# A change to a kernel

A Trainium2 kernel in Tile for eight cores. Each change is traced through the code before it is run; then its result is given, and at the end why.

## The inputs

From the reference program:

~~~python
kernel_name = 'mk_adaln_ffn_d1_seqx_r4_5651e8'
_drawn_inputs = setup_float32
def setup_float32(seed: int=0):
    np.random.seed(seed)
    _w = jnp.asarray
    def _rec_inputs():
        import jax
        import jax.numpy as jnp
        _rk = jax.random.key(0)
        x = 7.22e-05 + 1 * jax.random.normal(jax.random.fold_in(_rk, 1), (8, 512, 256), jnp.float32)
        _lenS = 512 - jax.random.randint(jax.random.fold_in(_rk, 7), (8,), 0, max(1, 512 // 4) + 1, jnp.int32)
        _lenS2 = 512 - jax.random.randint(jax.random.fold_in(_rk, 8), (8,), 0, max(1, 512 // 4) + 1, jnp.int32)
        cond_2048 = 0.997298 + 0.498944 * jax.random.normal(jax.random.fold_in(_rk, 11), (8, 512), jnp.float32)
        return (x, cond_2048)
    x, cond_2048 = _rec_inputs()
    def _L0_cond_setup():
        import jax, jax.numpy as jnp
        import numpy as np
        EPS_IN = 1e-05
        EPS_DM = 1e-08
        def _dcoef(weight, style):
            return jax.lax.rsqrt(jnp.einsum('oi,bi->bo', jnp.square(weight), jnp.square(style)) + EPS_DM)
        key = jax.random.key(0)
        ks = jax.random.split(key, 7)
        B, S, H = (8, 256, 256)
        lim = 1.0 / np.sqrt(H)
        u = lambda k, shp: jax.random.uniform(k, shp, jnp.float32, -lim, lim)
        return {'x': jax.random.normal(ks[0], (B, S, H), jnp.float32), 'q_weight': u(ks[1], (H, H)), 'k_weight': u(ks[2], (H, H)), 'v_weight': u(ks[3], (H, H)), 'w_weight': u(ks[4], (H, H)), 'u_weight': u(ks[5], (H, H)), 'styles': jax.random.normal(ks[6], (B, 2 * H), jnp.float32) * 0.5 + 1.0, 'num_heads': 16}
    _L0_cond_all = _L0_cond_setup()
    _L0_cond_in = {k: v for k, v in _L0_cond_all.items() if k in ('q_weight', 'k_weight', 'v_weight', 'w_weight', 'u_weight')}
    del _L0_cond_all
    def _L0_ffn_setup():
        import jax, jax.numpy as jnp
        import numpy as np
        INT8_MAX = 127.0
        def _absmax_scale(x, axes):
            amax = jnp.max(jnp.abs(x), axis=axes, keepdims=True)
            return jnp.maximum(amax, 1e-12) / INT8_MAX
        key = jax.random.key(0)
        k1, k2 = jax.random.split(key)
        lhs = jax.random.normal(k1, (4, 2048, 256), dtype=jnp.float32)
        rhs = jax.random.normal(k2, (256, 256), dtype=jnp.float32)
        return {'lhs': lhs, 'rhs': rhs}
    _L0_ffn_all = _L0_ffn_setup()
    _L0_ffn_in = {k: v for k, v in _L0_ffn_all.items() if k in ('rhs',)}
    del _L0_ffn_all
    return {'x': x, 'cond_2048': cond_2048, 'L0_cond_q_weight': _L0_cond_in['q_weight'], 'L0_cond_k_weight': _L0_cond_in['k_weight'], 'L0_cond_v_weight': _L0_cond_in['v_weight'], 'L0_cond_w_weight': _L0_cond_in['w_weight'], 'L0_cond_u_weight': _L0_cond_in['u_weight'], 'L0_ffn_rhs': _L0_ffn_in['rhs']}
def setup_float32(seed=0):
    import zlib
    import numpy as np
    out = dict(_drawn_inputs(seed))
    spreads = {}
    factors = {}
    for name, (base, spread) in spreads.items():
        noise = np.random.default_rng([zlib.crc32(name.encode()), seed]).standard_normal(out[name].shape)
        drawn = base * np.exp(spread * noise) if base else spread * noise
        out[name] = jnp.asarray(drawn.astype(out[name].dtype))
    for name, factor in factors.items():
        out[name] = (out[name] * factor).astype(out[name].dtype)
    return out
def setup_inputs():
    return {k: jnp.asarray(v).astype(jnp.bfloat16) for k, v in setup_float32(0).items()}
~~~

## The kernel

This version passes the check below.

~~~python
from concourse import bass, mybir
from concourse.libnrt import (
    PhysicalAddress,
    get_dma_mask_from_physical,
    logical_to_physical_core_id,
)
BF = mybir.dt.bfloat16
F16 = mybir.dt.float16
F32 = mybir.dt.float32
I32 = mybir.dt.int32
ACT = mybir.ActivationFunctionType
ALU = mybir.AluOpType
AX = mybir.AxisListType
ENG = mybir.EngineType
GROUP = [list(range(8))]
SAFE = 64.0
def input_shard_spec():
    ranks = ("core_a", "core_b", "hbm")
    return {"x": (ranks, None, None), "cond_2048": (ranks, None)}
def _core0_of(arm):
    first = arm.logical - arm.logical % 8
    return logical_to_physical_core_id(first, arm.node_id_4, trn_type="TRN2")
def kernel(tc, ins, outs):
    nc = tc.nc
    V, S, T, G = nc.vector, nc.scalar, nc.tensor, nc.gpsimd
    x_in, cond = ins["x"], ins["cond_2048"]
    out = outs[0]
    with (
        tc.sbuf_pool(name="sb", bufs=1) as sb,
        tc.tile_pool(name="work", bufs=2) as wk,
        tc.tile_pool(name="ps", bufs=2, space=bass.MemoryType.PSUM) as ps,
    ):
        every = sb.tile([128, 8, 4, 256], BF, name="every")
        o_all = sb.tile([128, 4, 256], BF, name="o_all")
        with tc.collective(replica_groups=GROUP, shared_outs=[every[:]], sems=5) as cc:
            with tc.manual_schedule():
                _compute(tc, ins, sb, wk, ps, o_all)
            _deliver(tc, cc, every, o_all, out)
def _deliver(tc, cc, every, o_all, out):
    nc = tc.nc
    out_v = out.rearrange("r (p j) n -> p r j n", j=4)
    parts = [(slice(0, 128), j) for j in range(3)] + [(slice(0, 64), 3), (slice(64, 128), 3)]
    for arm in tc.SwitchCoreId([ENG.Pool, ENG.SP], n=256):
        rank = arm.logical % 8
        dst = _core0_of(arm)
        if rank == 0:
            inc = 0
            for r in range(1, 8):
                src = logical_to_physical_core_id(arm.logical + r, arm.node_id_4, trn_type="TRN2")
                inc += bin(get_dma_mask_from_physical(src, dst)).count("1")
            cc.wait_entry_barrier(synchronizes=[every[:]])
            for i, (rows, j) in enumerate(parts):
                if rows.start == 0:
                    nc.sync.dma_start(out=out_v[:, 0, j, :], in_=o_all[:, j, :])
                cc.wait_inc(cc.sems[i], inc, acquire=[every[rows, :, j, :]])
                nc.sync.dma_start(out=out_v[rows, 1:8, j, :], in_=every[rows, 1:8, j, :])
        else:
            pa = PhysicalAddress.from_phys(dst, node_id=arm.node_id_4)
            for i, (rows, j) in enumerate(parts):
                cc.remote_dma(
                    every[rows, rank, j, :], o_all[rows, j, :], remote_sem=cc.sems[i], pid=pa.pnc,
                    routing_id=pa.rid, dma_engine_mask=get_dma_mask_from_physical(int(arm) % 128, dst),
                )
def _compute(tc, ins, sb, wk, ps, o_all):
    nc = tc.nc
    V, S, T, G = nc.vector, nc.scalar, nc.tensor, nc.gpsimd
    x_in, cond = ins["x"], ins["cond_2048"]
    turn = [0]
    def bank(shape, dt, name, tag="m"):
        if tag == "m":
            turn[0] ^= 1
            tag = "m%d" % turn[0]
        return ps.tile(shape, dt, name=name, tag=tag, bufs=3 if tag == "s" else 1)
    x = sb.tile([128, 4, 256], BF, name="x")
    sB = sb.tile([128, 512], BF, name="sB")
    x_v = x_in[0].rearrange("(p j) h -> p j h", j=4)
    w = {n: sb.tile([128, 2, 256], BF, name="w_" + n) for n in "qkvwu"}
    rhs = sb.tile([128, 2, 256], BF, name="rhs")
    def load_w(eng, n):
        eng.dma_start(out=w[n][:], in_=ins["L0_cond_%s_weight" % n].rearrange("(c p) h -> p c h", p=128))
    nc.sync.dma_start(out=x[:, 0:2, :], in_=x_v[:, 0:2, :])
    nc.scalar.dma_start(out=sB[:], in_=cond[0, :].partition_broadcast(128))
    load_w(nc.scalar, "q")
    load_w(nc.sync, "k")
    nc.sync.dma_start(out=x[:, 2:4, :], in_=x_v[:, 2:4, :])
    for n in "vwu":
        load_w(nc.sync, n)
    nc.sync.dma_start(out=rhs[:], in_=ins["L0_ffn_rhs"].rearrange("(c p) n -> p c n", p=128))
    S.preload_act_table_set("natural_log_exp_and_others")
    zero = sb.tile([128, 512], BF, name="zero")
    V.memset(zero[:], 0.0)
    ident = sb.tile([128, 128], BF, name="ident")
    G.affine_select(
        out=ident[:], in_=zero[:, 0:128], compare_op=ALU.not_equal, fill=1.0, base=0,
        pattern=[[-1, 128]], channel_multiplier=1,
    )
    ones = sb.tile([128, 2, 32], BF, name="ones")
    V.memset(ones[:], 0.0)
    V.memset(ones[:, 0, 0:16], 1.0)
    V.memset(ones[:, 1, 16:32], 1.0)
    e5 = sb.tile([128, 1], F32, name="e5")
    V.memset(e5[:], 1e-5)
    e8 = sb.tile([128, 1], F32, name="e8")
    V.memset(e8[:], 1e-8)
    wqk = sb.tile([128, 2, 2, 512], BF, name="wqk")
    wqk2 = sb.tile([128, 2, 2, 512], BF, name="wqk2")
    vaug = sb.tile([128, 4, 16, 32], BF, name="vaug")
    V.memset(wqk[:], 0.0)
    G.memset(wqk2[:, 1], 0.0)
    G.memset(vaug[:, 0], 1.0)
    kone = sb.tile([128, 1], F32, name="kone")
    V.memset(kone[:], 0.0)
    blk = sb.tile([128, 32], BF, name="blk")
    V.memset(blk[:], 1.0)
    V.memset(wqk2[:, 0], 0.0)
    identh = sb.tile([128, 128], F16, name="identh")
    def block_columns():
        G.affine_select(out=blk[:], in_=blk[:], compare_op=ALU.is_ge, fill=0.0, base=0, pattern=[[-32, 32]], channel_multiplier=1)
        G.affine_select(out=blk[:], in_=blk[:], compare_op=ALU.is_ge, fill=0.0, base=15, pattern=[[32, 32]], channel_multiplier=-1)
    def late_constants():
        G.tensor_copy(identh[:], ident[:])
        for j in range(4):
            G.affine_select(
                out=kone[:], in_=kone[:], compare_op=ALU.not_equal, fill=1.0,
                base=-(32 * j + 16), pattern=[[0, 1]], channel_multiplier=1,
            )
    def hold(wp, n, cols=256):
        for _ in range(n):
            T.matmul(wp[:, 0:cols], zero[:, 0:128], zero[:, 0:cols])
    def spin(n, cols=512):
        hold(bank([128, 512], F32, "wp"), n, cols)
    spin(6)
    scol_p = bank([128, 4], F32, "scol_p")
    for i in range(4):
        T.matmul(scol_p[:, i : i + 1], sB[0:1, i * 128 : (i + 1) * 128], ones[0:1, 0, 0:1])
    scol = sb.tile([128, 4], F32, name="scol")
    scol2 = sb.tile([128, 2], BF, name="scol2")
    S.copy(scol[:], scol_p[:])
    S.activation(scol2[:], scol_p[:, 0:2], ACT.Square)
    xs = sb.tile([128, 4, 256], BF, name="xs")
    st = sb.tile([128, 4, 6], F32, name="st")
    mv = sb.tile([128, 4, 2], F32, name="mv")
    rstd = sb.tile([128, 4], F32, name="rstd")
    xn = sb.tile([128, 4, 256], BF, name="xn")
    xT = sb.tile([128, 2, 512], BF, name="xT")
    def style_x(j, eng):
        eng.tensor_tensor(xs[:, j, :], x[:, j, :], sB[:, 0:256], ALU.mult)
    def stats(j):
        V.bn_stats(st[:, j, :], xs[:, j, :])
    def aggregate(h):
        for j in (2 * h, 2 * h + 1):
            V.bn_aggr(mv[:, j, :], st[:, j, :])
    def root_ln(h):
        s = slice(2 * h, 2 * h + 2)
        S.activation(rstd[:, s], mv[:, s, 1], ACT.Ln, bias=e5[:])
    def root_exp(h):
        s = slice(2 * h, 2 * h + 2)
        S.activation(rstd[:, s], rstd[:, s], ACT.Exp, scale=-0.5)
    def scale_x(j):
        V.tensor_scalar(xn[:, j, :], xs[:, j, :], mv[:, j, 0:1], rstd[:, j : j + 1], ALU.subtract, ALU.mult)
    style_x(1, G)
    style_x(0, V)
    stats(0)
    stats(1)
    aggregate(0)
    for j in (2, 3):
        style_x(j, G)
    G.memset(vaug[:, 1:4], 1.0)
    block_columns()
    def spread(ap, e):
        return ap.rearrange("p c (o j e d) -> p (c o) j e d", o=2, j=4, e=2)[:, :, :, e, :]
    def slots(ap, e):
        return ap.rearrange("p c (o e j s) -> p (c o) e j s", o=2, e=2, j=4)[:, :, e, :, 0:16]
    def flip_w(src, name, tag="m"):
        p_ = bank([128, 2, 256], BF, name, tag)
        for oc in range(2):
            for c in range(2):
                T.transpose(p_[:, c, oc * 128 : (oc + 1) * 128], src[:, oc, c * 128 : (c + 1) * 128], ident[:])
        return p_
    wt = {}
    for i, nm in ((1, "k"), (0, "q")):
        wt[i] = flip_w(w[nm], "wqk_p", "s")
    dqk = sb.tile([128, 4, 2], F32, name="dqk")
    def demod_qk(gs):
        d_p = bank([128, 4, 2], F32, "d_p")
        for g in gs:
            for i in range(2):
                for c in range(2):
                    T.matmul(
                        d_p[:, g, i : i + 1], wqk2[:, i, c, g * 128 : (g + 1) * 128],
                        scol2[:, c : c + 1], start=(c == 0), stop=(c == 1),
                    )
        gs = slice(gs[0], gs[-1] + 1)
        return d_p[:, gs, :], dqk[:, gs, :]
    def copy_q(e):
        S.copy(slots(wqk[:, 0], e), spread(wt[0][:], e))
    def square_q(e):
        S.activation(slots(wqk2[:, 0], e), spread(wt[0][:], e), ACT.Square)
    def square_k(e):
        V.tensor_tensor(slots(wqk2[:, 1], e), slots(wqk[:, 1], e), slots(wqk[:, 1], e), ALU.mult)
    for e in range(2):
        V.tensor_copy(slots(wqk[:, 1], e), spread(wt[1][:], e))
    root_ln(0)
    root_exp(0)
    scale_x(0)
    scale_x(1)
    copy_q(0)
    square_q(0)
    copy_q(1)
    square_q(1)
    square_k(0)
    square_k(1)
    spin(4, 256)
    xt_p = [bank([128, 256], BF, "xt_p", "s") for _ in range(2)]
    for i in range(2):
        for c in range(2):
            T.transpose(xt_p[c][:, i * 128 : (i + 1) * 128], xn[:, i, c * 128 : (c + 1) * 128], ident[:])
    d0, dq0 = demod_qk([0])
    S.activation(dq0, d0, ACT.Ln, bias=e8[:])
    V.tensor_copy(xT[:, 0, 0:256], xt_p[0][:])
    S.copy(xT[:, 1, 0:256], xt_p[1][:])
    S.activation(dq0, dq0, ACT.Exp, scale=-0.5)
    spin(4, 256)
    stats(2)
    stats(3)
    aggregate(1)
    qkT = sb.tile([128, 2, 4, 512], BF, name="qkT")
    qT, kT = qkT[:, 0], qkT[:, 1]
    def project(g, h, tag="m"):
        ts = slice(h * 256, h * 256 + 256)
        p_ = bank([128, 2, 256], F32, "qk_p", tag)
        for i in range(2):
            for c in range(2):
                T.matmul(p_[:, i, :], wqk[:, i, c, g * 128 : (g + 1) * 128], xT[:, c, ts], start=(c == 0), stop=(c == 1))
        V.tensor_tensor(qkT[:, :, g, ts], p_[:], dqk[:, g, :].unsqueeze(2).to_broadcast([128, 2, 256]), ALU.mult)
    def project_first():
        ts = slice(0, 256)
        k_p, q_p = (bank([128, 256], F32, "qk_p", "s") for _ in range(2))
        for c in range(2):
            for i, p_ in ((1, k_p), (0, q_p)):
                T.matmul(p_[:], wqk[:, i, c, 0:128], xT[:, c, ts], start=(c == 0), stop=(c == 1))
        V.tensor_scalar(kT[:, 0, ts], k_p[:], dqk[:, 0, 1:2], None, ALU.mult)
        S.activation(qT[:, 0, ts], q_p[:], ACT.Copy, scale=dqk[:, 0, 0:1])
    wvT = sb.tile([128, 2, 256], BF, name="wvT")
    def project_v(h, tag="m"):
        v_p = bank([128, 2, 256], F32, "v_p", tag)
        for k2 in range(2):
            for c in range(2):
                kt = h * 2 + k2
                T.matmul(v_p[:, k2, :], xT[:, c, kt * 128 : (kt + 1) * 128], wvT[:, c, :], start=(c == 0), stop=(c == 1))
        V.tensor_copy(vaug[:, h * 2 : h * 2 + 2, :, 0:16], v_p[:].rearrange("p c (n d) -> p c n d", n=16))
    def score(s_ap, u, j, kt):
        oc, q0, nq, e = u[:4]
        r = slice(32 * j, 32 * j + 32)
        T.matmul(s_ap, kT[r, oc * 2 + e, kt * 128 : (kt + 1) * 128], qT[r, oc * 2 + e, q0 : q0 + nq])
    def qk(us):
        nq, kts = us[0][2], us[0][4]
        tiles = [bank([128, 2, len(kts), nq], F32, "s_p", "s") for _ in us]
        fill(us, tiles)
        return tiles
    def fill(us, tiles):
        for k, kt in enumerate(us[0][4]):
            for u, s_p in zip(us, tiles):
                for j2 in range(2):
                    score(s_p[:, j2, k, :], u, u[5] * 2 + j2, kt)
    def expo(s_p, u):
        oc, q0, nq, e, kts, jj = u
        pt = wk.tile([128, 2, len(kts), nq], BF, name="pt", bufs=16)
        S.activation(pt[:], s_p[:], ACT.Exp, scale=0.25)
        for j2 in range(2):
            for k, kt in enumerate(kts):
                for t in range(nq // 128):
                    cell[oc, q0 // 128 + t, 2 * (jj * 2 + j2) + e, kt] = pt[:, j2, k, t * 128 : (t + 1) * 128]
        return pt
    cell = {}
    acc = {}
    def weigh(oc, t, es=(0, 1), tag="m", before=None):
        if (oc, t) not in acc:
            acc[oc, t] = bank([128, 1, 8, 32], F32, "pv", tag)
        for e in es:
            for j in range(4):
                hd = 2 * j + e
                for kt in range(4):
                    T.matmul(
                        acc[oc, t][:, 0, hd, :], cell.pop((oc, t, hd, kt)), vaug[:, kt, oc * 8 + hd, :],
                        start=(hd == 0 and kt == 0), stop=(kt == 3), skip_group_check=True,
                    )
        if before:
            before()
        if 1 in es:
            finish(oc, t, acc.pop((oc, t)))
    last_rec = sb.tile([128, 8], F32, name="last_rec")
    def weigh_last(hds, place):
        for hd in hds:
            for kt in range(4):
                T.matmul(
                    place(hd), cell.pop((1, 3, hd, kt)), vaug[:, kt, 8 + hd, :],
                    start=(hd in (0, 4) and kt == 0), stop=(kt == 3), skip_group_check=True,
                )
    def finish_last(hs, held):
        V.reciprocal(last_rec[:, hs], held[:, :, 16])
        V.tensor_tensor(
            at[:, 3, 128:256].rearrange("p (n d) -> p n d", n=8)[:, hs, :], held[:, :, 0:16],
            last_rec[:, hs].unsqueeze(2).to_broadcast([128, held.shape[1], 16]), ALU.mult,
        )
    at = sb.tile([128, 4, 256], BF, name="at")
    atT = sb.tile([128, 2, 512], BF, name="atT")
    def finish(oc, t0, held):
        nt = held.shape[1]
        rec = wk.tile([128, nt, 8], F32, name="rec")
        V.reciprocal(rec[:], held[:, :, :, 16])
        V.tensor_tensor(
            at[:, t0 : t0 + nt, oc * 128 : (oc + 1) * 128].rearrange("p t (n d) -> p t n d", n=8),
            held[:, :, :, 0:16], rec[:].unsqueeze(3).to_broadcast([128, nt, 8, 16]), ALU.mult,
        )
    def flip_at(ts, ocs=(0, 1), tag="m"):
        p_ = bank([128, len(ocs), len(ts) * 128], BF, "at_p", tag)
        for i, oc in enumerate(ocs):
            for k, t in enumerate(ts):
                T.transpose(p_[:, i, k * 128 : (k + 1) * 128], at[:, t, oc * 128 : (oc + 1) * 128], ident[:])
        V.tensor_copy(atT[:, ocs[0] : ocs[-1] + 1, ts[0] * 128 : ts[-1] * 128 + 128], p_[:])
    d2 = sb.tile([128, 6], F32, name="d2")
    cvec = sb.tile([128, 2], F32, name="cvec")
    wvT2 = sb.tile([128, 2, 256], BF, name="wvT2")
    wsc = {n: sb.tile([128, 2, 256], BF, name="wsc" + n) for n in "wu"}
    wwT = sb.tile([128, 2, 256], BF, name="wwT")
    wuT = sb.tile([128, 2, 256], BF, name="wuT")
    M = sb.tile([128, 2, 256], BF, name="M")
    ws = {}
    def square_v():
        G.tensor_tensor(wvT2[:], wvT[:], wvT[:], ALU.mult)
    def style_w(n):
        ws[n] = sb.tile([128, 2, 256], F32, name="ws" + n)
        for oc in range(2):
            G.tensor_tensor(ws[n][:, oc, :], w[n][:, oc, :], sB[:, 256:512], ALU.mult)
    def sum_w(n, i):
        for oc in range(2):
            junk = wk.tile([128, 256], BF, name="junk")
            V.scalar_tensor_tensor(
                junk[:], ws[n][:, oc, :], 1.0, ws[n][:, oc, :], ALU.mult, ALU.mult,
                accum_out=d2[:, i + oc : i + oc + 1],
            )
    def demod_v():
        dv_p = bank([128, 2], F32, "dv_p")
        for oc in range(2):
            for c in range(2):
                T.matmul(dv_p[:, oc : oc + 1], wvT2[:, c, oc * 128 : (oc + 1) * 128], scol2[:, c : c + 1], start=(c == 0), stop=(c == 1))
        V.tensor_copy(d2[:, 0:2], dv_p[:])
    def demod():
        S.activation(d2[:], d2[:], ACT.Ln, bias=e8[:])
        S.activation(d2[:], d2[:], ACT.Exp, scale=-0.5)
    def scale_w():
        V.tensor_tensor(cvec[:], d2[:, 0:2], scol[:, 2:4], ALU.mult)
        for i, n in ((4, "u"), (2, "w")):
            for oc in range(2):
                G.tensor_tensor(wsc[n][:, oc, :], w[n][:, oc, :], d2[:, i + oc : i + oc + 1].to_broadcast([128, 256]), ALU.mult)
    def flip_u():
        p_ = flip_w(wsc["u"], "wut_p")
        for c in range(2):
            V.tensor_scalar(wuT[:, c, :], p_[:, c, :], cvec[:, c : c + 1], None, ALU.mult)
    def flip_ww():
        p_ = flip_w(wsc["w"], "wwt_p")
        for c in range(2):
            V.tensor_scalar(wwT[:, c, :], p_[:, c, :], cvec[:, c : c + 1], None, ALU.mult)
    def merge():
        m_p = bank([128, 2, 256], F32, "m_p")
        for hc in range(2):
            for c in range(2):
                T.matmul(m_p[:, hc, :], w["v"][:, c, hc * 128 : (hc + 1) * 128], wuT[:, c, :], start=(c == 0), stop=(c == 1))
        V.tensor_copy(M[:], m_p[:])
    ramax = sb.tile([128, 2], F32, name="ramax")
    rsc = sb.tile([128, 2], F32, name="rsc")
    rinv = sb.tile([128, 2], F32, name="rinv")
    rq = sb.tile([128, 2, 256], F16, name="rq")
    rd = sb.tile([128, 2, 256], BF, name="rd")
    rdT = sb.tile([128, 2, 256], BF, name="rdT")
    def rhs_a():
        p_ = bank([128, 2, 256], BF, "rt_p")
        for kc in range(2):
            for c in range(2):
                T.transpose(p_[:, c, kc * 128 : (kc + 1) * 128], rhs[:, kc, c * 128 : (c + 1) * 128], ident[:])
        V.tensor_reduce(ramax[:], p_[:], AX.X, ALU.max, apply_absolute_value=True)
        V.tensor_scalar(rsc[:], ramax[:], 1e-12, 1.0 / 127.0, ALU.max, ALU.mult)
        V.reciprocal(rinv[:], rsc[:])
        for c in range(2):
            V.tensor_scalar(rq[:, c, :], p_[:, c, :], rinv[:, c : c + 1], 1536.0, ALU.mult, ALU.add)
    def rhs_scale():
        for c in range(2):
            V.tensor_scalar(rd[:, c, :], rq[:, c, :], 1536.0, rsc[:, c : c + 1], ALU.subtract, ALU.mult)
    def rhs_b():
        p_ = bank([128, 2, 256], BF, "r2_p")
        for c in range(2):
            for kc in range(2):
                T.transpose(p_[:, kc, c * 128 : (c + 1) * 128], rd[:, c, kc * 128 : (kc + 1) * 128], ident[:])
        V.tensor_copy(rdT[:], p_[:])
    qsq = sb.tile([128, 4, 512], BF, name="qsq")
    ksq = sb.tile([128, 4, 512], BF, name="ksq")
    past = sb.tile([128, 512], BF, name="past")
    bad = sb.tile([128, 2], BF, name="bad")
    cnt = sb.tile([1, 1], I32, name="cnt")
    def square(g0, h, eng=G):
        ts, gs = slice(h * 256, h * 256 + 256), slice(g0, g0 + 2)
        for src, dst in ((qT, qsq), (kT, ksq)):
            eng.tensor_tensor(dst[:, gs, ts], src[:, gs, ts], src[:, gs, ts], ALU.mult)
    def norms(i):
        p_ = bank([128, 512], F32, "nrm")
        for g in range(4):
            T.matmul(p_[32 * g : 32 * g + 32, :], blk[:], (qsq, ksq)[i][:, g, :], tile_position=(0, 32 * g), skip_group_check=True)
        V.scalar_tensor_tensor(
            past[:], p_[:], 4.0 * SAFE, zero[:], ALU.is_gt, ALU.add, accum_out=bad[:, i : i + 1],
        )
    def norms_count():
        p_ = bank([1, 1], F32, "nc_p")
        for i in range(2):
            T.matmul(p_[:], bad[:, i : i + 1], ones[:, 0, 0:1], start=(i == 0), stop=(i == 1))
        V.tensor_copy(cnt[:], p_[:])
    def shifted(redo, pre):
        qf, kf = (qkT[:, i].rearrange("p g t -> p (g t)") for i in range(2))
        strips = [slice(32 * j, 32 * j + 32) for j in range(4)]
        scr = bank([128, 512], F32, "scr")
        V.tensor_scalar(kT, kT, kone[:], None, ALU.add)
        mx = sb.tile([128, 4, 32], F32, name="mx")
        mxb = sb.tile([128, 128], BF, name="mxb")
        kb = sb.tile([128, 512], BF, name="kb")
        qb = sb.tile([128, 128], BF, name="qb")
        V.memset(mx[:], 0.0)
        with tc.For_i(0, 2048, 512) as go:
            with tc.For_i(0, 512, 128) as qo:
                V.tensor_copy(kb[:], kf[:, bass.ds(go, 512)])
                V.tensor_copy(qb[:], qf[:, bass.ds(go + qo, 128)])
                for j, r in enumerate(strips):
                    T.matmul(scr[:], qb[r, :], kb[r, :])
                    V.tensor_reduce(mx[:, j, 16:17], scr[:], AX.X, ALU.max)
                V.tensor_scalar(mxb[:], mx[:].rearrange("p j s -> p (j s)"), -1.0, None, ALU.mult)
                T.matmul(scr[:, 0:128], mxb[:], ident[:])
                qs = qf[:, bass.ds(go + qo, 128)]
                V.tensor_tensor(qs, qs, scr[:, 0:128], ALU.add)
        vf = vaug[:].rearrange("p c n s -> p (c n s)")
        pt1 = sb.tile([128, 256], BF, name="pt1")
        held = bank([128, 2, 8, 32], F32, "pv2", "s")
        T.matmul(held[:].rearrange("p t n s -> p (t n s)"), zero[:, 0:128], zero[:], start=True, stop=False, skip_group_check=True)
        for e in range(2):
            with tc.For_i(0, 4) as kt:
                V.tensor_copy(kb[:, 0:128], kf[:, bass.ds(kt * 128 + e * 512, 128)])
                for j, r in enumerate(strips):
                    hd = 2 * j + e
                    T.matmul(scr[:, 0:256], kb[r, 0:128], qT[r, e, 0:256])
                    S.activation(pt1[:], scr[:, 0:256], ACT.Exp, scale=0.25)
                    for t in range(2):
                        T.matmul(
                            held[:, t, hd, :], pt1[:, t * 128 : (t + 1) * 128], vf[:, bass.ds(kt * 512 + hd * 32, 32)],
                            start=False, stop=False, skip_group_check=True,
                        )
        finish(0, 0, held)
        for us, pts in redo:
            for u, pt in zip(us, pts):
                for j2 in range(2):
                    s_p = scr[:].rearrange("p (c q) -> p c q", c=2)
                    for k, kt in enumerate(u[4]):
                        score(s_p[:, k, :], u, u[5] * 2 + j2, kt)
                    S.activation(pt[:, j2], s_p, ACT.Exp, scale=0.25)
        fill(*pre)
    tl = {}
    def tail_y(j, tag="m"):
        y_p = tl[j] = bank([128, 256], F32, "y_p", tag)
        for c in range(2):
            T.matmul(y_p[:], xT[:, c, j * 128 : (j + 1) * 128], M[:, c, :], start=(c == 0), stop=False)
    def tail_a(j, ocs=(0, 1)):
        for oc in ocs:
            T.matmul(tl[j][:], atT[:, oc, j * 128 : (j + 1) * 128], wwT[:, oc, :], start=False, stop=(oc == 1))
    am, ls, li = (sb.tile([128, 4], F32, name=nm) for nm in ("am", "ls", "li"))
    def one(ap, j):
        return ap[:, j : j + 1]
    def largest(js):
        for j in js:
            V.tensor_reduce(one(am, j), tl[j][:], AX.X, ALU.max, apply_absolute_value=True)
    def quantise(js):
        for j in js:
            V.tensor_scalar(one(ls, j), one(am, j), 1e-12, 1.0 / 127.0, ALU.max, ALU.mult)
        for j in js:
            V.reciprocal(one(li, j), one(ls, j))
        for j in js:
            yq = wk.tile([128, 256], F16, name="yq")
            V.tensor_scalar(yq[:], tl[j][:], one(li, j), 1536.0, ALU.mult, ALU.add)
            tl[j] = yq
    def tail_b(j, tag="m"):
        yq = tl[j]
        t_p = bank([128, 2, 128], F16, "t_p", tag)
        for c in range(2):
            T.transpose(t_p[:, c, :], yq[:, c * 128 : (c + 1) * 128], identh[:])
        yT = wk.tile([128, 2, 128], BF, name="yT")
        V.tensor_scalar(yT[:], t_p[:], 1536.0, None, ALU.subtract)
        tl[j] = yT
    def tail_c(j, tag="m"):
        yT = tl[j]
        f_p = bank([128, 256], F32, "f_p", tag)
        for c in range(2):
            T.matmul(f_p[:], yT[:, c, :], rdT[:, c, :], start=(c == 0), stop=(c == 1))
        V.scalar_tensor_tensor(o_all[:, j, :], f_p[:], one(ls, j), x[:, j, :], ALU.mult, ALU.add)
    groups = []
    for oc in range(2):
        for kts in ((0, 1), (2, 3)):
            groups += [[(oc, 0, 256, e, kts, jj) for jj in range(2)] for e in range(2)]
    for q0 in (256, 384):
        for oc in range(2):
            groups += [[(oc, q0, 128, e, (0, 1, 2, 3), jj) for jj in range(2)] for e in range(2)]
    n = len(groups)
    def flip_x23():
        p_ = bank([128, 2, 256], BF, "xt_p")
        for i in range(2):
            for c in range(2):
                T.transpose(p_[:, c, i * 128 : (i + 1) * 128], xn[:, 2 + i, c * 128 : (c + 1) * 128], ident[:])
        V.tensor_copy(xT[:, :, 256:512], p_[:])
    project_first()
    dp, dqr = demod_qk([1, 2, 3])
    root_ln(1)
    S.activation(dqr, dp, ACT.Ln, bias=e8[:])
    root_exp(1)
    S.activation(dqr, dqr, ACT.Exp, scale=-0.5)
    wv_p = flip_w(w["v"], "wvt_p", "s")
    V.tensor_copy(wvT[:], wv_p[:])
    tiles = {0: qk(groups[0])}
    first = expo(tiles[0][0], groups[0][0])
    square_v()
    style_w("u")
    style_w("w")
    scale_x(2)
    scale_x(3)
    project(1, 0)
    flip_x23()
    def L(f, *a):
        return lambda: f(*a)
    steps = {
        0: [L(project, 0, 1), L(project_v, 0), L(square, 0, 0)],
        1: [L(project, 1, 1), L(project, 2, 0), L(sum_w, "u", 4)],
        2: [L(project, 3, 0), L(square, 0, 1), L(project, 2, 1), L(sum_w, "w", 2)],
        3: [L(square, 2, 0), L(project_v, 1), L(project, 3, 1), L(square, 2, 1, V), late_constants],
        4: [demod_v, L(weigh, 0, 0), L(norms, 0)],
        5: [L(norms, 1), L(weigh, 0, 1, (0, 1), "m", norms_count), demod, scale_w],
        6: [rhs_a, L(spin, 6, 256)],
        7: [flip_u, rhs_scale, flip_ww],
        8: [L(weigh, 1, 0), rhs_b],
        9: [merge, L(weigh, 1, 1), L(flip_at, [0])],
        10: [L(flip_at, [1]), L(weigh, 0, 2)],
        11: [L(tail_y, 0, "m0"), L(tail_a, 0), L(tail_y, 1, "m1"), L(tail_a, 1), L(largest, (0, 1)), L(quantise, (0, 1))],
        12: [L(weigh, 1, 2, (0, 1), "m0"), L(tail_b, 0, "m1")],
        13: [L(flip_at, [2], (0, 1), "m0"), L(weigh, 0, 3, (0, 1), "m1"), L(tail_c, 0, "m0")],
        14: [
            L(tail_b, 1, "m1"), L(tail_y, 2, "m0"), L(tail_a, 2), L(largest, (2,)), L(tail_c, 1, "m1"),
            L(quantise, (2,)),
        ],
        15: [],
    }
    pts = {}
    for p in range(n):
        if p == 7:
            flag = nc.values_load(cnt[0:1, 0:1], engines=(ENG.PE, ENG.Activation, ENG.DVE, ENG.Pool, ENG.SP), min_val=0, max_val=1 << 18)
        ta, tb = tiles.pop(p)
        pa = expo(ta, groups[p][0]) if p else first
        if p + 1 < n:
            tiles[p + 1] = qk(groups[p + 1])
        pts[p] = pa, expo(tb, groups[p][1])
        if p == 7:
            with tc.If(flag > 0, preferred_fallthrough_block=False):
                shifted([(groups[g], pts[g]) for g in range(4, 8)], (groups[8], tiles[8]))
        for f in steps[p]:
            f()
    held = [bank([128, 4, 32], F32, "pv", "s") for _ in range(2)]
    def place(hd):
        return held[hd // 4][:, hd % 4, :]
    weigh_last((0, 2), place)
    flip_at([3], (0,), "m1")
    tail_y(3, "m1")
    tail_a(3, (0,))
    weigh_last((4, 6, 1, 3), place)
    tail_b(2, "m0")
    finish_last(slice(0, 4), held[0][:])
    tail_c(2, "m0")
    weigh_last((5, 7), place)
    finish_last(slice(4, 8), held[1][:])
    flip_at([3], (1,), "m0")
    idle = bank([128, 512], F32, "idle", "s")
    hold(idle, 3)
    tail_a(3, (1,))
    hold(idle, 13)
    largest((3,))
    quantise((3,))
    tail_b(3, "m0")
    hold(idle, 4)
    tail_c(3, "s")
~~~

## The check

Each version is built for the chip and then run in the instruction-level simulator with its race detector on. The run must end, and the outputs must be finite and agree with the reference within bounds. A version can fail by a data race, a semaphore race, a deadlock, NaN or inf, wrong values, a read of memory that it has not written, or a refusal by the build. The simulator fills memory that was never written with NaN and refuses most reads of bytes that still belong to an earlier tile. Tile gives a tile its slot at its first write; tiles of one tag take their slots in the order in which the code first writes them, while other ready work may be reordered; a deadlock over slots is found when the kernel is built. The race detector takes semaphore waits and drains, with what follows from them, as order. Queue order serves between TensorE's matmuls and transposes, except in the row-tile case below; on another engine it does not order a compute instruction's write after an earlier compute instruction's read, whatever the distance. It also counts as data races, when nothing orders them, two engines on one PSUM bank and 32-partition quadrant, reads included; two matmuls from different row tiles of one tiling mode into one bank and quadrant; and two Pool instructions in which different Q7 cores both read or both write the same 16 partitions, the cores being counted from each operand's start partition. A wait on an engine's compute instruction covers its earlier compute instructions. Most reads of SBUF or PSUM bytes last written under another tensor's name are refused, padding included.

## Change 1, to the kernel above

~~~diff
--- before.py
+++ after.py
@@ -65,12 +65,8 @@
     nc = tc.nc
     V, S, T, G = nc.vector, nc.scalar, nc.tensor, nc.gpsimd
     x_in, cond = ins["x"], ins["cond_2048"]
-    turn = [0]
     def bank(shape, dt, name, tag="m"):
-        if tag == "m":
-            turn[0] ^= 1
-            tag = "m%d" % turn[0]
-        return ps.tile(shape, dt, name=name, tag=tag, bufs=3 if tag == "s" else 1)
+        return ps.tile(shape, dt, name=name, tag=tag, bufs={"s": 3, "m": 2}[tag])
     x = sb.tile([128, 4, 256], BF, name="x")
     sB = sb.tile([128, 512], BF, name="sB")
     x_v = x_in[0].rearrange("(p j) h -> p j h", j=4)
@@ -297,8 +293,10 @@
                     place(hd), cell.pop((1, 3, hd, kt)), vaug[:, kt, 8 + hd, :],
                     start=(hd in (0, 4) and kt == 0), stop=(kt == 3), skip_group_check=True,
                 )
-    def finish_last(hs, held):
+    def finish_last(hs, held, between=None):
         V.reciprocal(last_rec[:, hs], held[:, :, 16])
+        if between:
+            between()
         V.tensor_tensor(
             at[:, 3, 128:256].rearrange("p (n d) -> p n d", n=8)[:, hs, :], held[:, :, 0:16],
             last_rec[:, hs].unsqueeze(2).to_broadcast([128, held.shape[1], 16]), ALU.mult,
@@ -541,14 +539,11 @@
         7: [flip_u, rhs_scale, flip_ww],
         8: [L(weigh, 1, 0), rhs_b],
         9: [merge, L(weigh, 1, 1), L(flip_at, [0])],
-        10: [L(flip_at, [1]), L(weigh, 0, 2)],
-        11: [L(tail_y, 0, "m0"), L(tail_a, 0), L(tail_y, 1, "m1"), L(tail_a, 1), L(largest, (0, 1)), L(quantise, (0, 1))],
-        12: [L(weigh, 1, 2, (0, 1), "m0"), L(tail_b, 0, "m1")],
-        13: [L(flip_at, [2], (0, 1), "m0"), L(weigh, 0, 3, (0, 1), "m1"), L(tail_c, 0, "m0")],
-        14: [
-            L(tail_b, 1, "m1"), L(tail_y, 2, "m0"), L(tail_a, 2), L(largest, (2,)), L(tail_c, 1, "m1"),
-            L(quantise, (2,)),
-        ],
+        10: [L(flip_at, [1]), L(tail_y, 0), L(tail_a, 0), L(tail_y, 1), L(tail_a, 1), L(largest, (0, 1)), L(quantise, (0, 1))],
+        11: [L(weigh, 0, 2), L(tail_b, 0)],
+        12: [L(tail_c, 0), L(weigh, 1, 2), L(tail_b, 1)],
+        13: [L(flip_at, [2]), L(tail_c, 1), L(tail_y, 2), L(tail_a, 2), L(largest, (2,)), L(quantise, (2,))],
+        14: [L(weigh, 0, 3)],
         15: [],
     }
     pts = {}
@@ -569,22 +564,21 @@
     def place(hd):
         return held[hd // 4][:, hd % 4, :]
     weigh_last((0, 2), place)
-    flip_at([3], (0,), "m1")
-    tail_y(3, "m1")
-    tail_a(3, (0,))
+    tail_b(2)
     weigh_last((4, 6, 1, 3), place)
-    tail_b(2, "m0")
-    finish_last(slice(0, 4), held[0][:])
-    tail_c(2, "m0")
+    tail_y(3)
+    finish_last(slice(0, 4), held[0][:], L(flip_at, [3], (0,)))
     weigh_last((5, 7), place)
     finish_last(slice(4, 8), held[1][:])
-    flip_at([3], (1,), "m0")
+    tail_c(2, "s")
+    tail_a(3, (0,))
+    flip_at([3], (1,))
     idle = bank([128, 512], F32, "idle", "s")
     hold(idle, 3)
     tail_a(3, (1,))
     hold(idle, 13)
     largest((3,))
     quantise((3,))
-    tail_b(3, "m0")
+    tail_b(3)
     hold(idle, 4)
     tail_c(3, "s")
~~~

### Trace

1. The hunks, in order.
 - Hunk 1: `bank` loses the `turn` toggle. Tags "m0" and "m1" (one slot each) become one tag "m" with `bufs={"s": 3, "m": 2}[tag]`.
 - Hunk 2: `finish_last` gains `between`, run after `V.reciprocal` and before `V.tensor_tensor`.
 - Hunk 3: steps 10 to 14 are reordered. `tail_y/tail_a/largest/quantise` of j=0,1 move to step 10, `weigh(0,2)` to step 11, `weigh(0,3)` to step 14, and explicit tags go.
 - Hunk 4: the ending is reordered. `tail_b(2)` comes first, `tail_y(3)` next, `flip_at([3],(0,))` runs inside `finish_last`, `tail_c(2,"s")` uses tag "s", and `tail_a(3,(0,))` comes later.

2. Hunk 1, space and names. The largest "m" tile is `[128, 512]` F32, 2048 bytes, one bank; two slots make 2 banks. The "s" tag holds `[128, 2, 2, 256]` or `[128, 2, 4, 128]` F32, 4096 bytes, so 3 × 2 = 6 banks. That totals 8, which is all of PSUM. Does any call still pass "m0" or "m1", which would raise a KeyError? Steps 10 to 14 and the ending no longer do. The earlier calls pass "m", "s" or the default, including `L(weigh, 0, 1, (0, 1), "m", norms_count)`. The lookup always finds its key.

3. Hunk 1, code before step 10. There the old tags simply alternated, so tile k waited for tile k-2. With two shared slots, tile k needs any one slot free, which is no stricter. In `shifted`, `scr` takes one "m" slot. At p=7 the preceding "m" tiles are `rt_p` and step 6's `wp`: `rt_p` is last read by the `rq` operations in `rhs_a`, and `wp` is only written by its spin. Both have no later access, so a slot is free there. `pv2` is the third "s" tile beside the two of group 8, as before.

4. Hunk 3, data order. Groups 8 and 9 are q0=256 oc=0, 10 and 11 are oc=1; 12 and 13 are q0=384 oc=0, 14 and 15 are oc=1.
 - `weigh(0,2)` at step 11 needs groups 8, 9: written by p=9.
 - `weigh(1,2)` at step 12 needs 10, 11: written by p=11.
 - `weigh(0,3)` at step 14 needs 12, 13: written by p=13.
 - `weigh_last` needs 14, 15, after the loop.
 No `cell.pop` meets a missing key.

5. Does the later `weigh(0,2)` starve the 16 `pt` slots? Two tiles per group: groups 0 to 7 take all 16. Groups 0 to 3 are finished with at step 5 (`weigh(0,1)`), which frees 8 for groups 8 to 11. Groups 4 to 7 are finished with at step 9 (`weigh(1,1)`), which frees 8 for groups 12 to 15, starting at p=12. Nothing waits on a tile of group 8 or above.

6. Reads of `at` and `atT`. Step 10's `tail_a(0)` reads `atT[:, :, 0:128]` from step 9's `flip_at([0])`, whose `at[:,0]` came from `weigh(0,0)` at step 4 and `weigh(1,0)` at step 8. `tail_a(1)` reads columns 128:256 from step 10's own `flip_at([1])`, after `weigh(0,1)` and `weigh(1,1)`. `M` is written in `merge`, step 9; `wwT` in step 7. Step 13's `flip_at([2])` follows `finish(0,2)` and `finish(1,2)`. All bytes exist before their first read.

7. "m" slots through steps 10 to 14, in first-write order.
 - Step 10: `at_p[1]`, `y_p0`, `y_p1`. `y_p0` takes the slot of `at_p[0]`, already copied; `y_p1` that of `at_p[1]`, copied by `V.tensor_copy` before. Two are live, and no third is written until `quantise((0, 1))` has read both.
 - Step 11: `pv(0,2)` and `t_p0` take those two.
 - Step 12: `f_p0` follows `finish(0,2)`; `pv(1,2)` follows the `yT` read of `t_p0`; `t_p1` follows the `f_p0` read.
 - Step 13: `at_p[2]`, `f_p1`, `y_p2` each find the tile two back already consumed.
 - Step 14: `pv(0,3)` beside `y_p2`, which `quantise((2,))` has read.
 At no first write do two other tiles still have accesses to come, so walking the code in order makes progress.

8. The `wk` tiles with 2 slots. `yq0`, `yq1` are written at step 10; `yq2` at step 13 needs `yq0`, last read by `tail_b(0)` at step 11. `yq3` needs `yq1`, last read at step 12. `yT2` needs `yT0`, last read by `tail_c(0)` at step 12; `yT3` needs `yT1`, read by `tail_c(1)` at step 13. These close. `identh` comes from `late_constants` in step 3.

9. Hunk 4, "m" slots. `t_p2` is beside `pv(0,3)`; `pv(0,3)` has been read by `finish`, so `y_p3` takes a slot, say A. `y_p3` stays live until `quantise((3,))`. `at_p` for oc=0 takes B after the `yT2` read of `t_p2`, and its copy follows at once. Then `flip_at([3],(1,))` needs a slot while `y_p3` still holds A. If slots turned strictly in rotation, this tile would be due A, and A is released only after `tail_a(3,(1,))`, which needs this very tile's copy: a cycle. Is a slot bound to rotation? The documented scheduler allocates from a free pool, or emits a wait. B was consumed by the `atT` copy, so B serves. `t_p3` again finds B, or A after `quantise`. No cycle on that description.

10. Hunk 4, "s" slots. `held[0]`, `held[1]`, then `f_p2` from `tail_c(2,"s")`, `idle`, `f_p3`. Group 15's tiles were read by its two `expo` calls. `f_p2` comes after both `finish_last` calls, so `held[0]` and `held[1]` have no later access; `idle` and `f_p3` likewise have a free slot.

11. Accumulation. `y_p3` opens with `start=(c == 0)` in `tail_y(3)`, and `tail_a(3,(0,))` and `tail_a(3,(1,))` add without start. Between them come transposes and starts into other tiles. The Trainium skill says a first matmul clears written-bits over its own 2 KiB bank only; each tile owns its banks, so the partial sum in A keeps its bits. In `held[0]`, head 0 starts before 2, 1, 3; in `held[1]`, head 4 starts before 6, 5, 7. Each other head finds clear bits and overwrites, then accumulates.

12. `between`. `finish_last(slice(0, 4), held[0][:], L(flip_at, [3], (0,)))` runs after heads 0 to 3. The flip reads `at[:, 3, 0:128]`, written by `finish(0,3)` at step 14; the later `V.tensor_tensor` writes columns 128:192 only. No overlap. `L` is defined above this use. The flip for oc=1 follows both `finish_last` calls. No new operand kind appears: VectorE takes one PSUM input in each operation, and matmul outputs go to PSUM.

13. Delivery: every `o_all[:, j]` is written by one `tail_c(j)` for j=0..3, in `_compute`, before `_deliver`. Semaphores are untouched.

14. Weighing. No missing writer, no lost partial sum and no third live "m" tile was found. The riskiest new access is the first write of `at_p` in `flip_at([3],(1,))` while `y_p3` is open; it is closed by the earlier `V.tensor_copy(atT[...], p_[:])`, which frees the other slot, given allocation from a free pool. Should allocation be rotational, a deadlock would come instead. The forecast is a pass.

Verdict before the run: it passes the check (chance of passing: 85 in 100).

### Result

The version passed the check.

## Why change 1 passed

A near version deadlocked:

~~~text
concourse.bass_interp.DeadlockException: Deadlock detected!
Tile at_p_1310 (needed by I-1311, InstMatmult from kernel.py::322) is waiting for a slot of tag 'm0' of pool 'ps' (bufs=1); all of that tag's slots are held by y_p_1287.
If the tiles on a line above must be live at the same time, raise bufs= for their tag or give some of them another tag.
Core 0, ins I-1312, InstTensorCopy from kernel.py::323 deadlocked waiting for instruction I-1311, InstMatmult from kernel.py::322 to complete in instruction I-1312
Core 0, ins I-1314, InstMatmult from kernel.py::129 deadlocked waiting for instruction I-1311, InstMatmult from kernel.py::322 to start in instruction I-1314
[cut]
~~~

From that version to this one:

~~~diff
--- before.py
+++ after.py
@@ -66,10 +66,6 @@
     V, S, T, G = nc.vector, nc.scalar, nc.tensor, nc.gpsimd
     x_in, cond = ins["x"], ins["cond_2048"]
-    turn = [0]
     def bank(shape, dt, name, tag="m"):
-        if tag == "m":
-            turn[0] ^= 1
-            tag = "m%d" % turn[0]
-        return ps.tile(shape, dt, name=name, tag=tag, bufs=3 if tag == "s" else 1)
+        return ps.tile(shape, dt, name=name, tag=tag, bufs={"s": 3, "m": 2}[tag])
     x = sb.tile([128, 4, 256], BF, name="x")
     sB = sb.tile([128, 512], BF, name="sB")
~~~

The place most likely to break is the second flip at the end, while `y_p` of `tail_y(3)` is still open. That tile stays held until `quantise((3,))`. It cannot be finished before `tail_a(3,(1,))`, which reads the `atT` columns that `flip_at([3],(1,))` copies out of its own new `at_p` tile.

In the near version `turn[0] ^= 1` alternates "m0" and "m1", one slot each. From `tail_y(3)` on, the "m" requests run `y_p`, `at_p` (oc 0), `at_p` (oc 1), so the third gets the first one's tag. The message shows this: `at_p_1310` waits for 'm0', held by `y_p_1287`, at `bufs=1`. The copy I-1312 waits for I-1311; the oc 0 tile has the other tag, so the requesting call is `flip_at([3],(1,))`.

The passing version has `bufs={"s": 3, "m": 2}[tag]`: one tag, two slots, either usable. The oc 0 `at_p` slot is free once `V.tensor_copy(atT[...], p_[:])` has read it, so the oc 1 tile takes it beside the open `y_p`.

The deciding rule is that a tile takes any free slot of its own tag and no slot of another tag. The message shows the second half, the passing run the first. PSUM use is still 3 × 2 + 2 = 8 banks.

On a chip. No chip run of this version is shown, and a pass in the simulator leaves that open.

The trace in hindsight. The forecast was right. Step 9 decided it: it followed `y_p3` in slot A, put the oc 0 `at_p` in B, and named the cycle that follows if the next tile were tied to A; the near version's message, which is cut, prints the slot wait of that cycle. Its one open doubt, "If slots turned strictly in rotation", is settled by the pass: a strict rotation would have tied the oc 1 `at_p` to the open `y_p`. The counts of 8 banks, 16 `pt` slots and the `at` columns 128:192 were recounted and hold. Only that doubt about the builder rested on a guess; the run of `shifted` in the `flag > 0` arm is not confirmed by the printed result.

To carry over. When PSUM tile requests are reordered under tags that alternate by call count, find each tile that stays open across later requests and check whether one it depends on lands on the same one-slot tag. With one tag of two slots, check instead that the other slot's tile has been read by then.
